# A change to a kernel

A Trainium2 kernel in raw Bass. Each change is traced through the code before it is run; then its result is given, and at the end why.

## The inputs

From the reference program:

~~~python
kernel_name = 'mk_conv_preact_d4_conv_nhwc128_r2_9071e2'
~~~

The reference program's inputs, by name, type and shape:

~~~text
x: float32 [16, 48, 48, 64]
L0_conv_Wf: float32 [64, 132]
L0_conv_bf: float32 [132]
L0_conv_k0: float32 [3, 3, 1, 64]
L0_conv_k1: float32 [5, 5, 1, 64]
L0_conv_k2: float32 [7, 7, 1, 64]
L0_conv_Wh: float32 [64, 64]
L0_conv_bh: float32 [64]
L0_conv_gamma: float32 [64]
L0_conv_beta: float32 [64]
L0_conv_Wp: float32 [64, 64]
L0_conv_bp: float32 [64]
L1_conv_ln_w: float32 [64]
L1_conv_ln_b: float32 [64]
L1_conv_w1: float32 [512, 64]
L1_conv_w2: float32 [64, 256]
L2_conv_A_kernel: float32 [64, 7, 7]
L2_conv_B_kernel: float32 [64, 7, 7]
L2_conv_gate_A_kernel: float32 [64, 7, 7]
L2_conv_gate_B_kernel: float32 [64, 7, 7]
L2_conv_W_out: float32 [64, 64]
L2_conv_b_out: float32 [64]
L3_conv_kernel: float32 [3, 3, 64, 64]
L3_conv_bias: float32 [64]
L3_conv_offset_w: float32 [3, 3, 64, 18]
L3_conv_offset_b: float32 [18]
~~~

## The kernel

This version passes the check below. Parts that the changes do not touch are left out, as marked.

~~~python
import concourse.bass as bass
from concourse import mybir
from collections import namedtuple
from contextlib import ExitStack
FP32 = mybir.dt.float32
BF16 = mybir.dt.bfloat16
I32 = mybir.dt.int32
U32 = mybir.dt.uint32
ALU = mybir.AluOpType
ACT = mybir.ActivationFunctionType
AX = mybir.AxisListType
B, H, W, C = 16, 48, 48, 64
HW = H * W
PITCH = W + 4
PP = PITCH + W
NR = H // 2
J = HW // 128
NG = C // 2
GN_N = 2.0 * HW
FP8_MAX = 448.0
ORG = 50
# ... lines 22 to 30 left out
TAB = (H + 1) * (W + 1)
# ... lines 32 to 34 left out
    def image(self, index):
        assert self.n in (0, self.per), (self.n, self.per)
        self.base, self.n = index * self.per, 0
# ... lines 38 to 43 left out
def bc(ap, shape, axis):
    return ap.unsqueeze(axis).to_broadcast(shape)
def sems(nc, ctx, names):
    handles = [nc.alloc_semaphore(name=n) for n in names.split()]
    def give_back():
        nc.clear_and_free_semaphores(handles)
        nc.all_engine_barrier()
    ctx.callback(give_back)
    return namedtuple("Semaphores", names)(*handles)
class Tensors:
    def __init__(self, nc, ctx, ins, out):
        def sb(name, shape, dt=FP32):
            return ctx.enter_context(nc.sbuf_tensor(name, shape, dt))
        self.ins, self.out = ins, out
        self.zl0 = nc.dram_tensor("zl0", (C, ZL0), FP32).ap()
        self.zl2 = nc.dram_tensor("zl2", (C, 3, ZL2), FP32).ap()
        self.q = nc.dram_tensor("q_all", (B, HW, C), FP32).ap()
        self.x1 = nc.dram_tensor("x1_all", (B, HW, C), FP32).ap()
        self.x2 = nc.dram_tensor("x2_all", (B, HW, C), FP32).ap()
        self.x3 = nc.dram_tensor("x3_all", (B, HW, C), FP32).ap()
        self.table = [nc.dram_tensor(f"corner_table{k}", (TAB, 4 * C), FP32).ap() for k in range(2)]
        self.ident = sb("ident", [128, 128])
# ... lines 66 to 78 left out
        self.wo = sb("wo", [C + 1, C])
        self.wk = sb("wk", [128, 4, C])
        self.wk5 = sb("wk5", [C + 1, C])
        self.wo_lr = sb("wo_lr", [128, 3, 18])
        self.wo_c = sb("wo_c", [C + 1, 3, 18])
# ... lines 84 to 87 left out
def apv(t, offset, dims):
    return bass.AP(t.tensor, t.offset + offset, dims)
def phase_prep(nc, T):
    I = T.ins
    with ExitStack() as ctx:
        def sb(name, shape, dt=FP32):
            return ctx.enter_context(nc.sbuf_tensor(name, shape, dt))
        S = sems(nc, ctx, "p_load p_taps p_const p_dve p_pe p_zero p_pad p_toep")
# ... lines 96 to 125 left out
        block = ctx.enter_context(nc.Block())
# ... lines 127 to 151 left out
        def _(sp):
# ... lines 153 to 160 left out
            for i in range(7):
                h = (i - 3) % H
                slot, par = ((h - (H - 4)) // 2) % (H // 2), h % 2
                for j in range(7):
                    p = par * PITCH + W - 1 - (j - 3) % W
                    src = I["L2_conv_A_kernel"][:, i, j:j + 1].rearrange("c j -> j c")
# ... lines 167 to 185 left out
        def _(pool):
# ... lines 187 to 196 left out
            nc.gpsimd.memset(T.ident[:, :], 0.0).then_inc(S.p_const, 1)
# ... lines 198 to 200 left out
            nc.gpsimd.affine_select(out=T.mirror[:, :], in_=T.mirror[:, :], compare_op=ALU.not_equal, fill=1.0,
                                    base=1 - W, pattern=[[1, PP]], channel_multiplier=1).then_inc(S.p_const, 1)
# ... lines 203 to 207 left out
            nc.gpsimd.affine_select(out=side[:, :], in_=side[:, :], compare_op=ALU.is_ge, fill=0.0,
                                    base=-PITCH, pattern=[[0, PP]], channel_multiplier=1).then_inc(S.p_const, 1)
# ... lines 210 to 212 left out
        def _(dve):
# ... lines 214 to 223 left out
            p0, p2 = z0[:, :].ap[0][0], z2[:, :, :].ap[0][0]
            for l, k in enumerate(KS0):
# ... lines 226 to 228 left out
                dst = apv(z0[:, :], ORG + r0 * PITCH - flip * pad, [[p0, C], [-PITCH, k], [flip, k]])
                v.tensor_copy(dst, kt[l][:, :, :])
            for s in range(3):
                tap = k2[:, s, :].rearrange("p (i j) -> p i j", j=7)
                r0 = s * ND2 + 5 - 3
                for ver, (j0, n, sh) in enumerate(((0, 0, 0), (0, 3, W), (4, 3, -W))):
                    dst = apv(z2[:, :, :], ver * ZL2 + ORG + r0 * PITCH + 3, [[p2, C], [PITCH, 7], [-1, 7]])
                    v.tensor_copy(dst, tap)
                    if n:
                        dst = apv(z2[:, :, :], ver * ZL2 + ORG + r0 * PITCH + 3 - j0 - sh, [[p2, C], [PITCH, 7], [-1, n]])
# ... lines 239 to 259 left out
            link(v.tensor_tensor(wb, wb, bc(sab[:, :], [128, 2, C], 2), ALU.mult))
# ... lines 261 to 286 left out
        def _(pe):
            pe.wait_ge(S.p_pe, 1)
            nc.tensor.matmul(ps[0:C, 0:C], cmean[:, :], T.wp[0:C, :], start=True, stop=True)
            nc.tensor.matmul(ps[0:C + 1, 128:128 + C], beta65[:, :], wpr[0:C, :], start=True, stop=True).then_inc(S.p_pe, 1)
            pe.wait_ge(S.p_pe, 3)
            for t in range(2):
                nc.tensor.transpose(psb[0:C, t, :], wab[:, t, :], T.identb[:, :])
                nc.tensor.transpose(psb[:, 2 + t, :], hm[:, t, :, :].rearrange("p a c -> p (a c)"), T.identb[:, :])
                nc.tensor.transpose(psb[0:C, 4 + t, :], parts[:, 2, t, :], T.identb[:, :])
                for k in range(3):
                    last = nc.tensor.transpose(psc[:, 2 * k + t, 0:C], parts2[:, k, 128 * t:128 * t + 128], T.identb[0:C, 0:C])
            last.then_inc(S.p_pe, 1)
class GroupNorm:
    def __init__(self, nc, ctx, T, np_, tiles, tag, sq=None):
        def sb(name, shape):
            return ctx.enter_context(nc.sbuf_tensor(tag + name, shape, FP32))
        self.nc, self.T, self.np_, self.tiles = nc, T, np_, tiles
        self.sq = sb("sq", [np_, tiles, C])[:, :, :] if sq is None else sq
        self.red = sb("red", [np_, 2 * C])
        self.ms = sb("ms", [np_, C])
        self.m2 = sb("m2", [np_, NG])
        self.rs = sb("rs", [np_, NG])
# ... lines 309 to 311 left out
        self.squared, self.reduced, self.summed, self.var, self.rstd = \
            [ctx.enter_context(nc.semaphore(tag + n)) for n in ("squared", "reduced", "summed", "var", "rstd")]
    def act_square(self, act, xs, n):
        act.wait_ge(self.reduced, n + 1)
        self.nc.scalar.activation(self.sq, xs, ACT.Square).then_inc(self.squared, 1)
    def pe_sum(self, pe, n):
        pe.wait_ge(self.reduced, n + 2)
        self.nc.tensor.matmul(self.ps[:, :], (self.T.onesp if self.np_ == PP else self.T.onesg)[:, :], self.red[:, :],
                              start=True, stop=True).then_inc(self.summed, 1)
    def pool_rstd(self, pool, n):
# ... lines 322 to 337 stand in the diff
        link(v.scalar_tensor_tensor(self.d[:, :].rearrange("p (g t) -> p g t", t=2), bc(mean, g2, 2), -1.0,
                                    bc(self.rs[:, :], g2, 2), ALU.mult, ALU.mult))
    def rows(self, ap):
        return bc(ap[:, :], [self.np_, self.tiles, C], 1)
def pair_dma(nc, eng, tile, dram, n, sem, load):
    for h, part in enumerate(halves(tile)):
        side = dram[bass.ds(n, 1), h, :, :, :].rearrange("a w r c -> (a w) r c")
        with nc.allow_non_contiguous_dma(reason="256-byte rows"):
            eng.dma_start(part, side).then_inc(sem, 16) if load else eng.dma_start(side, part).then_inc(sem, 16)
def phase_a(nc, T):
    xd = T.ins["x"].rearrange("b (r h) w c -> b h w r c", h=2)
    qd = T.q.rearrange("b (r h w) c -> b h w r c", h=2, w=W)
    with ExitStack() as ctx:
        def sb(name, shape, dt=FP32):
            return ctx.enter_context(nc.sbuf_tensor("a_" + name, shape, dt))
        QG, CG = 8, 6
        S = sems(nc, ctx, "a_x_in0 a_x_in1 a_x_used a_ones a_xn a_dve a_xt_full a_xt_free a_q_full a_c_full a_q_free a_c_free a_q_ready a_q_out0 a_q_out1")
        x_in, q_out = (S.a_x_in0, S.a_x_in1), (S.a_q_out0, S.a_q_out1)
        gn = GroupNorm(nc, ctx, T, PP, NR, "a_gn_")
        xs = sb("xs", [PP, 2, NR, C])
        xn = sb("xn", [PP, NR, C + 1])
# ... lines 359 to 364 left out
        block = ctx.enter_context(nc.Block())
        @block.sync
        def _(sp):
            def load(n, i, u):
                sp.wait_ge(S.a_x_used, n + 1)
                pair_dma(nc, sp, xs[:, u, :, :], xd, n, x_in[u], True)
# ... lines 371 to 386 left out
        def _(pool):
            nc.gpsimd.memset(xs[:, :, :, :], 0.0).then_inc(S.a_ones, 1)
            nc.gpsimd.memset(xm[:, :, :], 0.0)
            nc.gpsimd.memset(xn[:, :, C:C + 1], 1.0).then_inc(S.a_ones, 1)
            with pool.Fori(0, B) as n:
                gn.pool_rstd(pool, n)
        @block.scalar
        def _(act):
# ... lines 395 to 397 left out
            with act.Fori(0, B // 2) as i:
                for u in range(2):
# ... lines 400 to 402 left out
                    for g in range(NR // 4):
                        act.wait_ge(S.a_xt_full, n * (NR // 4) + g + 1)
                        nc.scalar.activation(xt[:, 4 * g:4 * g + 4, :], pst[g % 2][:, :, :], ACT.Copy)
                        for h in (0, PITCH):
                            dst = apv(xm[:, :, :], 4 * g * PP + h + W - 1, [list(xm[:, :, :].ap[0]), [PP, 4], [-1, W]])
                            last = nc.scalar.activation(dst, pst[g % 2][:, :, h:h + W], ACT.Copy)
                        last.then_inc(S.a_xt_free, 1)
                    for g in range(NR // QG):
                        act.wait_ge(S.a_q_full, n * (NR // QG) + g + 1)
                        nc.scalar.activation(qs[:, u, QG * g:QG * g + QG, :], psq[g][:, :, :], ACT.Copy).then_inc(S.a_q_free, 1)
# ... lines 413 to 415 left out
        def _(dve):
            link = Link(dve, S.a_dve, 5)
            dve.sem_inc(gn.reduced, 1)
# ... lines 419 to 421 left out
            with dve.Fori(0, B // 2) as i:
                for u in range(2):
# ... lines 424 to 428 left out
                    nc.vector.tensor_tensor(xn[:, :, 0:C], xn[:, :, 0:C], gn.rows(gn.d), ALU.add).then_inc(S.a_xn, 1)
                    dve.wait_ge(S.a_xn, n + 1)
                    dve.sem_inc(S.a_x_used, 1)
                    for g in range(NR // CG):
                        dve.wait_ge(S.a_c_full, n * (NR // CG) + g + 1)
                        dst = T.R[:, :, bass.ds(n * NR + CG * g, CG)].rearrange("p c r -> p r c")
                        nc.vector.tensor_copy(dst, psc[g % 2][:, :, :]).then_inc(S.a_c_free, 1)
        @block.tensor
        def _(pe):
# ... lines 438 to 458 left out
    for k, off in enumerate(range(-reach, reach + 1)):
        last = nc.tensor.matmul(ps, lhs_of(off), rhs_of(off), start=(k == 0), stop=(off == reach))
# ... lines 461 to 463 left out
def phase_b(nc, T):
# ... lines 465 to 467 left out
    with ExitStack() as ctx:
        def sb(name, shape, dt=FP32):
            return ctx.enter_context(nc.sbuf_tensor("b_" + name, shape, dt))
        S = sems(nc, ctx, "b_zero b_in0 b_c0 b_c1 b_c2 b_g0 b_g1 b_g2 b_acc b_dve b_t_free b_mean b_ctx b_mir "
                          "b_t_in0 b_t_in1 b_t_in2 b_t_in3")
# ... lines 473 to 483 left out
        block = ctx.enter_context(nc.Block())
# ... lines 485 to 494 left out
        def _(sp):
            def load(c, k):
                sp.wait_ge(S.b_t_free, c + 1)
                for hi in range(2):
                    src = bass.AP(T.zl0.tensor, T.zl0.offset + ORG + PITCH * (1 - hi) - (W - 1) + c * ZL0, [[1, W], [1, TL0]])
                    sp.dma_start(halves(tt[k])[hi][:, :], src).then_inc(t_in[k], 16)
            sp.wait_ge(S.b_zero, 2 + 3 * NS)
            with sp.Fori(0, C // NS) as i:
                for k in range(NS):
                    load(NS * i + k, k)
        @block.gpsimd
        def _(pool):
            for t in b0 + b1 + b2 + tt:
                v3 = t[:, :, :] if len(t.shape) == 3 else t[:, :]
                nc.gpsimd.memset(v3, 0.0).then_inc(S.b_zero, 1)
            pool.wait_ge(S.b_zero, 2 + 3 * NS)
            with pool.Fori(0, C // 2) as i:
                for k in range(2):
                    c = 2 * i + k
                    pool.wait_ge(S.b_c0, c + 1)
                    src = T.R[:, bass.ds(c, 1), :].rearrange("p a (b r) -> p (a b) r", b=B)
                    nc.gpsimd.tensor_copy(b0[k][:, :, mid], src).then_inc(S.b_in0, 1)
        @block.tensor
        def _(pe):
# ... lines 519 to 523 left out
            def body(c, k, on):
                for l in range(3):
# ... lines 526 to 535 left out
                    src = ((b0[kk % 2], b1[kk], b2[kk])[l])
# ... lines 537 to 591 left out
def phase_c(nc, T):
# ... lines 593 to 596 left out
    with ExitStack() as ctx:
        def sb(name, shape, dt=FP32):
            return ctx.enter_context(nc.sbuf_tensor("c_" + name, shape, dt))
        S = sems(nc, ctx, "c_in0 c_in1 c_ones c_cs c_cs_used c_t_full c_t_free c_gw c_gwc c_gwr c_m_full c_m_free c_xo c_sq "
                          "c_var c_rstd c_dve c_aug c_u_full c_u_free c_o_full c_o_free c_x1 c_out0 c_out1")
        cin, cout = (S.c_in0, S.c_in1), (S.c_out0, S.c_out1)
        xs = sb("xs", [PP, 2, NR, C])
# ... lines 604 to 615 left out
        psw = ctx.enter_context(nc.psum_tensor("c_psw", [PP, C], FP32))
        block = ctx.enter_context(nc.Block())
        GT, GM = NR // 4, NR // 8
# ... lines 619 to 643 left out
        def _(pool):
            nc.gpsimd.memset(xs[:, :, :, :], 0.0)
            nc.gpsimd.memset(gw[:, :], 0.0)
            nc.gpsimd.memset(qs[:, :, :, :], 0.0).then_inc(S.c_ones, 1)
            nc.gpsimd.memset(cs[:, :, 1:2], 1.0).then_inc(S.c_ones, 1)
            with pool.Fori(0, B) as n:
                pool.wait_ge(S.c_cs_used, n + 1)
                src = T.R[:, :, bass.ds(n * NR, NR)].rearrange("p c r -> p r c")
                nc.gpsimd.tensor_copy(cs[:, :, 0:1], src[:, :, C + 3:C + 4])
                nc.gpsimd.tensor_copy(cs[:, :, 2:C + 2], src[:, :, 0:C]).then_inc(S.c_cs, 1)
                pool.wait_ge(S.c_var, n + 1)
                nc.gpsimd.tensor_tensor(rs[:, :], s2[:, :], T.mhalf[0:PP, 0:NR], ALU.pow).then_inc(S.c_rstd, 1)
# ... lines 656 to 746 left out
        def sb(name, shape, dt=FP32):
            return ctx.enter_context(nc.sbuf_tensor("l_" + name, shape, dt))
        S = sems(nc, ctx, "l_in0 l_in1 l_dve l_xn l_sqh l_var l_rstd l_hq l_ht_full l_tr_free l_tr_full l_ab_full l_relu l_g "
                          "l_gq l_o_full l_o_free l_x2 l_out0 l_out1 l_v l_e l_vv")
        lin, lout = (S.l_in0, S.l_in1), (S.l_out0, S.l_out1)
        gn = GroupNorm(nc, ctx, T, 128, J, "l_gn_")
        F = 4 * C
        xs = sb("xs", [128, 2, J, C])
        xn = sb("xn", [128, J, C])
        ex = sb("ex", [128, J, C])
        hq = sb("hq", [128, J, 2, C], BF16)
        ht = sb("ht", [128, J, 128], BF16)
# ... lines 759 to 774 left out
        block = ctx.enter_context(nc.Block())
# ... lines 776 to 796 left out
        def _(pool):
            with pool.Fori(0, B) as n:
                gn.pool_rstd(pool, n)
                pool.wait_ge(S.l_var, n + 1)
                nc.gpsimd.tensor_tensor(rs[:, :], s2[:, :], T.mhalf[:, 0:J], ALU.pow).then_inc(S.l_rstd, 1)
# ... lines 802 to 917 left out
def phase_d0(nc, T):
    sd = T.x2.rearrange("b (r h w) c -> b h w r c", h=2, w=W)
    with ExitStack() as ctx:
        def sb(name, shape, dt=FP32):
            return ctx.enter_context(nc.sbuf_tensor("n_" + name, shape, dt))
        S = sems(nc, ctx, "n_in0 n_in1 n_used n_zero n_dve n_scaled n_done")
        x_in = (S.n_in0, S.n_in1)
        gn = GroupNorm(nc, ctx, T, PP, NR, "n_gn_")
        xs = sb("xs", [PP, 2, NR, C])
        xa = sb("xa", [PP, 2, NR, C])
        block = ctx.enter_context(nc.Block())
        @block.sync
        def _(sp):
            sp.wait_ge(S.n_zero, 1)
            with sp.Fori(0, B // 2) as i:
                for u in range(2):
                    sp.wait_ge(S.n_used, 2 * i + u + 1)
                    pair_dma(nc, sp, xs[:, u, :, :], sd, 2 * i + u, x_in[u], True)
        @block.gpsimd
        def _(pool):
            nc.gpsimd.memset(xs[:, :, :, :], 0.0).then_inc(S.n_zero, 1)
            with pool.Fori(0, B) as n:
                gn.pool_rstd(pool, n)
        @block.scalar
        def _(act):
            with act.Fori(0, B // 2) as i:
                for u in range(2):
                    act.wait_ge(x_in[u], 32 * (i + 1))
                    gn.act_square(act, xs[:, u, :, :], 2 * i + u)
        @block.vector
        def _(dve):
# ... lines 949 to 951 left out
            with dve.Fori(0, B // 2) as i:
                for u in range(2):
# ... lines 954 to 959 left out
                    dst = T.R[:, 0:C, bass.ds(n * NR, NR)].rearrange("p c r -> p r c")
                    nc.vector.tensor_tensor(dst, xa[:, u, :, :], gn.rows(gn.d), ALU.add).then_inc(S.n_done, 1)
        @block.tensor
        def _(pe):
            with pe.Fori(0, B) as n:
                gn.pe_sum(pe, n)
def phase_d(nc, T):
    HL, HRT = 2, 4
    WD = NR + HL + HRT
    AR = 4
    with ExitStack() as ctx:
        def sb(name, shape, dt=FP32):
            return ctx.enter_context(nc.sbuf_tensor("d_" + name, shape, dt))
        S = sems(nc, ctx, "d_zero d_t_in0 d_t_in1 d_t_used d_st d_conv d_ps_free d_e d_bt d_sp d_dve d_at d_ea d_h d_abs d_exp d_exp2")
# ... lines 974 to 980 left out
        at = sb("at", [PP, B, AR])
# ... lines 982 to 987 left out
        block = ctx.enter_context(nc.Block())
        @block.sync
        def _(sp):
            sp.wait_ge(S.d_zero, 2)
            with sp.Fori(0, C // 2) as i:
                for k in range(2):
                    c = 2 * i + k
                    sp.wait_ge(S.d_t_used, c + 1)
                    for hi in range(2):
                        for ver, w0, nw in ((0, 3, W - 6), (1, 0, 3), (2, W - 3, 3)):
                            src = bass.AP(T.zl2.tensor, T.zl2.offset + c * (3 * ZL2) + ver * ZL2 + ORG + PITCH * (1 - hi) - (W - 1) + w0,
                                          [[1, nw], [1, TL2]])
                            dst = halves(tt[k])[hi][w0:w0 + nw, :, :].rearrange("p s t -> p (s t)")
                            sp.dma_start(dst, src).then_inc(t_in[k], 16)
        @block.gpsimd
        def _(pool):
            for k in range(2):
                nc.gpsimd.memset(tt[k][:, :, :], 0.0).then_inc(S.d_zero, 1)
            with pool.Fori(0, C // 2) as i:
                for k in range(2):
                    c = 2 * i + k
                    pool.wait_ge(S.d_t_used, c + 1)
                    src = T.R[:, bass.ds(c, 1), :].rearrange("p a (b r) -> p (a b) r", b=B)
                    nc.gpsimd.tensor_copy(st[k][:, :, HL:HL + NR], src)
                    nc.gpsimd.tensor_copy(st[k][:, :, 0:HL], src[:, :, NR - HL:NR])
                    nc.gpsimd.tensor_copy(st[k][:, :, HL + NR:WD], src[:, :, 0:HRT]).then_inc(S.d_st, 1)
        @block.tensor
        def _(pe):
# ... lines 1016 to 1031 left out
        def _(act):
            with act.Fori(0, C // 2) as i:
                for k in range(2):
# ... lines 1035 to 1041 left out
                    nc.scalar.activation(e2[:, :, :], at[:, :, :], ACT.Exp, scale=-1.0).then_inc(S.d_ea, 1)
# ... lines 1043 to 1049 left out
        def _(dve):
# ... lines 1051 to 1054 left out
            with dve.Fori(0, C // 2) as i:
                for k in range(2):
# ... lines 1057 to 1062 left out
                    v.tensor_tensor(at[:, :, :], ea[k][:, :, :], ap, ALU.mult).then_inc(S.d_at, 1)
# ... lines 1064 to 1081 left out
                    rc = T.R[:, bass.ds(c, 1), :].rearrange("p a (b r) -> p (a b) r", b=B)
# ... lines 1083 to 1087 left out
def phase_e(nc, T):
    x2d = T.x2.rearrange("b (r h w) c -> b h w r c", h=2, w=W)
    x3d = T.x3.rearrange("b (r h w) c -> b h w r c", h=2, w=W)
    x3t = T.x3.rearrange("b (j p) c -> b p j c", p=128)
    outd = T.out.rearrange("b h w c -> b (h w) c").rearrange("b (j p) c -> b p j c", p=128)
    tab = [t.rearrange("(y x) k -> x y k", y=H + 1) for t in T.table]
    KK, PAD = 9, W
    NI = J * KK * 2
    NBUF = 2
    with ExitStack() as ctx:
# ... lines 1098 to 1106 stand in the diff
        gn = GroupNorm(nc, ctx, T, PP, NR, "e_gn_", sq=xn[:, :, 1, :])
        ht = sb("ht", [C + 1, NR, PP])
        xlr = sb("xlr", [128, PAD + HW + PAD])
# ... lines 1110 to 1117 stand in the diff
        cw = sb("cw", [128, 2, J, KK, 4])
        idf = sb("idf", [128, J, KK])
# ... lines 1120 to 1125 stand in the diff
        psx = [ctx.enter_context(nc.psum_tensor(f"e_psx{k}", [128, 512], FP32)) for k in range(2)]
        psv = [ctx.enter_context(nc.psum_tensor(f"e_psv{k}", [128, 4, 128], FP32)) for k in range(2)]
        psw = ctx.enter_context(nc.psum_tensor("e_psw", [128, 2, 128], FP32))
        pso = [ctx.enter_context(nc.psum_tensor(f"e_pso{k}", [128, 6, C], FP32)) for k in range(2)]
        block = ctx.enter_context(nc.Block())
        GT, GM = NR // 4, NR // 8
        XG = 2 * GT + GM + 1
# ... lines 1133 to 1140 stand in the diff
                pair_dma(nc, sp, xs[:, :, :], x3d, n, S.e_x3_out, False)
                sp.wait_ge(S.e_xn, n + 1)
                sp.sem_inc(S.e_sp_go, 1)
                for dy in range(2):
                    for dx in range(2):
                        for h, part in enumerate(halves(xn)):
                            y0 = h - dy + 1
                            dst = tab[nu][1 - dx:1 - dx + W, y0:y0 + 2 * NR - 1:2, (2 * dy + dx) * C:(2 * dy + dx + 1) * C]
                            with nc.allow_non_contiguous_dma(reason="256-byte rows"):
                                sp.dma_start(dst, part[:, :, 0, :]).then_inc(S.e_table, 16)
                sp.wait_ge(S.e_x3_out, 32 * (n + 1))
                sp.sem_inc(S.e_sp_go, 1)
                sp.wait_ge(S.e_table, 128 * (n + 1))
                sp.sem_inc(S.e_sp_go, 1)
                sp.sem_inc(S.e_sv, 1)
            def second(n):
                sp.wait_ge(S.e_ot, n + 1)
                sp.sem_inc(S.e_sp_go, 1)
                with nc.allow_non_contiguous_dma(reason="256-byte rows"):
                    sp.dma_start(outd[bass.ds(n, 1), :, :, :].rearrange("a p j c -> (a p) j c"), xr[:, :, :]).then_inc(S.e_out, 16)
            def residual(n):
                with nc.allow_non_contiguous_dma(reason="256-byte rows"):
                    sp.dma_start(xr[:, :, :], x3t[bass.ds(n, 1), :, :, :].rearrange("a p j c -> (a p) j c")).then_inc(S.e_xr_in, 16)
            sp.sem_inc(S.e_sv, 1)
            sp.wait_ge(S.e_zero, 1)
            def image(n, nu):
                first(n + 1, 1 - nu)
                second(n)
                sp.wait_ge(S.e_out, 16 * (n + 1))
                sp.sem_inc(S.e_sp_go, 1)
                residual(n + 1)
            first(0, 0)
            residual(0)
            with sp.Fori(0, B // 2 - 1) as i:
                for u in range(2):
                    image(2 * i + u, u)
            image(B - 2, 0)
            second(B - 1)
            sp.wait_ge(S.e_out, 16 * B)
        @block.gpsimd
        def _(pool):
            nc.gpsimd.memset(xs[:, :, :], 0.0)
            nc.gpsimd.memset(ht[:, :, :], 0.0)
            nc.gpsimd.memset(xlr[:, :], 0.0)
            nc.gpsimd.memset(xc[:, :], 0.0).then_inc(S.e_zero, 1)
            pool.wait_ge(S.e_zero, 1)
            nc.gpsimd.memset(xc[C:C + 1, :], 1.0)
            nc.gpsimd.memset(vt5[C:C + 1, :], 1.0).then_inc(S.e_zero, 1)
# ... lines 1189 to 1219 stand in the diff
                    image(2 * i + u, u, True)
            image(B - 2, 0, True)
            image(B - 1, 1, False)
        @block.tensor
        def _(pe):
# ... lines 1225 to 1279 stand in the diff
                    o = pso[(3 * nu + j // 6) % 2][:, j % 6, :]
                    for q in range(4):
                        nc.tensor.matmul(o, vt[:, q, :], T.wk[:, q, :], start=(q == 0), stop=False)
# ... lines 1283 to 1355 stand in the diff
            link(v.tensor_scalar(y, y, 0.5, MAGIC, ALU.subtract, ALU.add))
            link(v.tensor_scalar(y, y, MAGIC, None, ALU.subtract))
            link(v.scalar_tensor_tensor(x, y, -float(W), t, ALU.mult, ALU.add))
            for k in range(KK):
                link(v.tensor_scalar(grid[:, :, k, 0], y, float(k // 3 - 1), None, ALU.add))
# ... lines 1361 to 1368 stand in the diff
                    v.tensor_tensor(xs[:, 8 * g:8 * g + 8, :], xs[:, 8 * g:8 * g + 8, :],
# ... lines 1370 to 1383 stand in the diff
                v.tensor_tensor(P[0], off, grid[:, :, :, :], ALU.add).then_inc(S.e_t_free, 1)
                dve.wait_ge(S.e_t_free, (n + 1) * XG + 2)
                link(v.tensor_scalar(P[0], P[0], -1.0, float(H), ALU.max, ALU.min))
# ... lines 1387 to 1392 left out
                link(v.scalar_tensor_tensor(idf[:, :, :], fl[:, :, :, 0], float(W + 1), fl[:, :, :, 1], ALU.mult, ALU.add))
                link(v.tensor_scalar(idf[:, :, :], idf[:, :, :], float(W + 2), None, ALU.add))
                v.tensor_copy(idx[:, nu, :], idf[:, :, :].rearrange("p j k -> p (j k)")).then_inc(S.e_idx, 1)
# ... lines 1396 to 1428 stand in the diff
        phase_prep(nc, T)
        with nc.sbuf_tensor("region", [PP, C + 4, B * NR], FP32) as region:
            T.R = region
            phase_a(nc, T)
            phase_b(nc, T)
            phase_c(nc, T)
            phase_l1(nc, T)
            phase_d0(nc, T)
            phase_d(nc, T)
            phase_e(nc, T)
_INS = ['x', 'L0_conv_Wf', 'L0_conv_bf', 'L0_conv_k0', 'L0_conv_k1', 'L0_conv_k2', 'L0_conv_Wh', 'L0_conv_bh',
        'L0_conv_gamma', 'L0_conv_beta', 'L0_conv_Wp', 'L0_conv_bp', 'L1_conv_ln_w', 'L1_conv_ln_b', 'L1_conv_w1',
        'L1_conv_w2', 'L2_conv_A_kernel', 'L2_conv_B_kernel', 'L2_conv_gate_A_kernel', 'L2_conv_gate_B_kernel',
        'L2_conv_W_out', 'L2_conv_b_out', 'L3_conv_kernel', 'L3_conv_bias', 'L3_conv_offset_w', 'L3_conv_offset_b']
def kernel(**inputs):
# ... lines 1444 to 1448 left out
    arrays, ins = {}, {}
    for name in _INS:
        a = _np.ascontiguousarray(inputs[name])
        arrays[f"in_{name}"] = a
        ins[name] = nc.dram_tensor(f"in_{name}", a.shape, _mybir.dt.from_np(a.dtype), kind="ExternalInput").ap()
    out = nc.dram_tensor("out_0", (B, H, W, C), _mybir.dt.float32, kind="ExternalOutput").ap()
    build(nc, ins, out)
    r = _run(nc, [arrays], core_ids=[0])
    return r.results[0]["out_0"]
~~~

## The check

Each version is built for the chip and then run in the instruction-level simulator with its race detector on. The run must end, and the outputs must be finite and agree with the reference within bounds. A version can fail by a data race, a semaphore race, a deadlock, NaN or inf, wrong values, a read of memory that it has not written, or a refusal by the build. The simulator fills memory that was never written with NaN and refuses most reads of bytes that still belong to an earlier tile.

## Change 1, to the kernel above

~~~diff
--- before.py
+++ after.py
@@ -322,16 +322,25 @@
         pool.wait_ge(self.var, n + 1)
         self.nc.gpsimd.tensor_tensor(self.rs[:, :], self.m2[:, :], self.T.mhalf[0:self.np_, :], ALU.pow).then_inc(self.rstd, 1)
     def dve_stats(self, dve, link, xs, n):
+        self.dve_sums(dve, xs, n)
+        self.dve_var(dve, link, n)
+        self.dve_scale(dve, link, n)
+    def dve_sums(self, dve, xs, n):
         v = self.nc.vector
         v.tensor_reduce(self.red[:, 0:C], xs.rearrange("p j c -> p c j"), AX.X, ALU.add)
         dve.wait_ge(self.squared, n + 1)
         v.tensor_reduce(self.red[:, C:2 * C], self.sq.rearrange("p j c -> p c j"), AX.X, ALU.add).then_inc(self.reduced, 1)
+    def dve_var(self, dve, link, n):
+        v = self.nc.vector
         dve.wait_ge(self.summed, n + 1)
         link(v.tensor_reduce(self.ms[:, :], self.ps[:, :].rearrange("p (g t) -> p g t", t=2), AX.X, ALU.add))
         mean, sqm = self.ms[:, 0:NG], self.ms[:, NG:C]
         link(v.tensor_tensor(self.m2[:, :], mean, mean, ALU.mult))
         link(v.scalar_tensor_tensor(self.m2[:, :], self.m2[:, :], -1.0, sqm, ALU.mult, ALU.add))
         v.tensor_scalar(self.m2[:, :], self.m2[:, :], 0.0, 1e-5, ALU.max, ALU.add).then_inc(self.var, 1)
+    def dve_scale(self, dve, link, n):
+        v = self.nc.vector
+        mean = self.ms[:, 0:NG]
         dve.wait_ge(self.rstd, n + 1)
         g2 = [self.np_, NG, 2]
         v.tensor_copy(self.a[:, :].rearrange("p (g t) -> p g t", t=2), bc(self.rs[:, :], g2, 2))
@@ -1098,9 +1107,10 @@
         def sb(name, shape, dt=FP32):
             return ctx.enter_context(nc.sbuf_tensor("e_" + name, shape, dt))
         S = sems(nc, ctx, "e_x2_in e_x3_out e_xr_in e_table e_out e_zero e_dve e_hs e_hs_used e_t_full e_t_free e_m_full e_x3 e_xn "
-                          "e_idx e_idx_used e_w e_iota e_sv e_m_free e_xn2 "
-                          "e_g0 e_g1 e_vw e_v_full e_v_free e_o_full e_o_free e_ot e_xdup e_grid e_sp_go e_pool_go")
-        gin = (S.e_g0, S.e_g1)
+                          "e_idx e_idx_used e_w e_iota e_sv e_m_free "
+                          "e_add e_sum e_g0a e_g0b e_g1a e_g1b e_vw e_v_full e_v_free e_o_full e_o_free e_ot e_xdup e_grid e_sp_go e_pool_go")
+        gin = ((S.e_g0a, S.e_g0b), (S.e_g1a, S.e_g1b))
+        PARTS = ((0, 4), (4, KK))
         xs = T.R[:, C:C + 4, :].rearrange("p a n -> p (a n)").rearrange("p (r c) -> p r c", c=C)
         hs = sb("hs", [PP, NR, C + 1])
         xn = sb("xn", [PP, NR, 2, C])
@@ -1110,8 +1120,8 @@
         xc = sb("xc", [C + 1, PAD + HW + PAD])
         grid = sb("grid", [128, J, KK, 2])
         ti = sb("ti", [128, J], I32)
-        tf = sb("tf", [128, 3, J])
         pos = sb("pos", [128, J, KK, 2])
+        tf = pos.rearrange("p j k t -> p (j k t)")
         fl = sb("fl", [128, J, KK, 2])
         wf = sb("wf", [128, J, KK, 2])
         wm = pos
@@ -1120,6 +1130,7 @@
         idx = sb("idx", [128, 2, J * KK], U32)
         gb = [sb(f"gb{k}", [128, KK * 4, C]) for k in range(NBUF)]
         vw = sb("vw", [128, 4, KK, C])
+        sm = sb("sm", [128, KK, C])
         vt = sb("vt", [128, 4, 128])
         vt5 = sb("vt5", [C + 1, 128])
         xr = sb("xr", [128, J, C])
@@ -1133,8 +1144,6 @@
         @block.sync
         def _(sp):
             def first(n, nu):
-                sp.wait_ge(S.e_xn2, n + 1)
-                sp.sem_inc(S.e_sp_go, 1)
                 pair_dma(nc, sp, xs[:, :, :], x2d, n, S.e_x2_in, True)
                 sp.wait_ge(S.e_x3, n + 1)
                 sp.sem_inc(S.e_sp_go, 1)
@@ -1189,31 +1198,21 @@
             pool.wait_ge(S.e_zero, 2)
             nc.gpsimd.memset(hs[:, :, C:C + 1], 1.0).then_inc(S.e_zero, 1)
             nc.gpsimd.iota(ti[:, :], [[128, J]], base=0, channel_multiplier=1).then_inc(S.e_iota, 1)
-            def first(n):
-                pool.wait_ge(S.e_hs_used, n + 1)
-                pool.sem_inc(S.e_pool_go, 1)
-                src = T.R[:, 0:C, bass.ds(n * NR, NR)].rearrange("p c r -> p r c")
-                nc.gpsimd.tensor_copy(hs[:, :, 0:C], src).then_inc(S.e_hs, 1)
-            def gathers(n, nu, j0, j1):
-                for j in range(j0, j1):
-                    k = j % NBUF
-                    pool.wait_ge(S.e_vw, n * J + j + 1)
-                    pool.sem_inc(S.e_pool_go, 1)
-                    for q in range(KK):
-                        off = bass.IndirectOffsetOnAxis(ap=idx[:, nu, j * KK + q:j * KK + q + 1], axis=0)
-                        nc.gpsimd.indirect_dma_start(gb[k][:, 4 * q:4 * q + 4, :].rearrange("p a c -> p (a c)"), None, T.table[nu], off)\
-                            .then_inc(gin[k], 16)
             def image(n, nu, ahead):
-                if ahead:
-                    first(n + 1)
                 pool.wait_ge(S.e_idx, n + 1)
                 pool.wait_ge(S.e_sv, n + 2)
                 pool.sem_inc(S.e_pool_go, 1)
-                gathers(n, nu, 0, NBUF)
-                if ahead:
-                    gn.pool_rstd(pool, n + 1)
-                gathers(n, nu, NBUF, J)
-            first(0)
+                for j in range(J):
+                    k = j % NBUF
+                    for part, (q0, q1) in enumerate(PARTS):
+                        pool.wait_ge(S.e_vw, 2 * (n * J + j) + 1 + part)
+                        pool.sem_inc(S.e_pool_go, 1)
+                        for q in range(q0, q1):
+                            off = bass.IndirectOffsetOnAxis(ap=idx[:, nu, j * KK + q:j * KK + q + 1], axis=0)
+                            nc.gpsimd.indirect_dma_start(gb[k][:, 4 * q:4 * q + 4, :].rearrange("p a c -> p (a c)"), None, T.table[nu], off)\
+                                .then_inc(gin[k][part], 16)
+                    if ahead and j == 5:
+                        gn.pool_rstd(pool, n + 1)
             gn.pool_rstd(pool, 0)
             with pool.Fori(0, B // 2 - 1) as i:
                 for u in range(2):
@@ -1225,55 +1224,60 @@
             pe.sem_inc(S.e_hs_used, 1)
             pe.sem_inc(S.e_v_full, 2)
             pe.wait_ge(S.e_zero, 3)
-            def first(n):
-                x = [0]
-                def bank():
-                    pe.wait_ge(S.e_t_free, n * XG + (x[0] + 1 if x[0] else 2))
-                    x[0] += 1
-                    return psx[(x[0] - 1) % 2]
-                pe.wait_ge(S.e_hs, n + 1)
-                for g in range(GT):
-                    p = bank()
-                    for k in range(4):
-                        last = nc.tensor.transpose(p[0:C + 1, k * PP:(k + 1) * PP], hs[:, 4 * g + k, :], T.ident[0:PP, 0:PP])
-                    last.then_inc(S.e_t_full, 1)
-                pe.wait_ge(S.e_t_full, n * XG + GT)
-                pe.sem_inc(S.e_hs_used, 1)
-                pe.wait_ge(S.e_m_free, n + 1)
-                for g in range(GM):
-                    p = bank()
-                    for k in range(8):
-                        last = nc.tensor.matmul(p[0:PP, k * C:(k + 1) * C], ht[:, 8 * g + k, :], T.wo[:, :], start=True, stop=True)
-                    last.then_inc(S.e_t_full, 1)
-                gn.pe_sum(pe, n)
-                pe.wait_ge(S.e_xdup, n + 1)
-                for g in range(GT):
-                    p = bank()
-                    for k in range(4):
-                        last = nc.tensor.transpose(p[:, k * PP:(k + 1) * PP], xn[:, 4 * g + k, :, :].rearrange("p a c -> p (a c)"), T.ident[0:PP, 0:PP])
-                    last.then_inc(S.e_t_full, 1)
-                p = bank()
-                pe.wait_ge(S.e_m_full, n + 1)
-                for j in range(J):
-                    o = p[:, 18 * j:18 * j + 18]
-                    for dy in range(3):
-                        t0 = PAD + 128 * j + (dy - 1) * W
-                        kc = C + 1 if dy == 1 else C
-                        nc.tensor.matmul(o, xlr[:, t0:t0 + 128], T.wo_lr[:, dy, :], start=(dy == 0), stop=False)
-                        last = nc.tensor.matmul(o, xc[0:kc, t0:t0 + 128], T.wo_c[0:kc, dy, :], start=False, stop=(dy == 2))
-                last.then_inc(S.e_t_full, 1)
-            def second(n, nu):
+            def piece(n, j):
+                def bank(x):
+                    pe.wait_ge(S.e_t_free, n * XG + (x + 1 if x else 2))
+                    return psx[x % 2]
+                if j < 2:
+                    if j == 0:
+                        pe.wait_ge(S.e_hs, n + 1)
+                    for g in range(GT // 2 * j, GT // 2 * (j + 1)):
+                        p = bank(g)
+                        for k in range(4):
+                            last = nc.tensor.transpose(p[0:C + 1, k * PP:(k + 1) * PP], hs[:, 4 * g + k, :], T.ident[0:PP, 0:PP])
+                        last.then_inc(S.e_t_full, 1)
+                if j == 2:
+                    pe.wait_ge(S.e_t_full, n * XG + GT)
+                    pe.sem_inc(S.e_hs_used, 1)
+                    pe.wait_ge(S.e_m_free, n + 1)
+                    for g in range(GM):
+                        p = bank(GT + g)
+                        for k in range(8):
+                            last = nc.tensor.matmul(p[0:PP, k * C:(k + 1) * C], ht[:, 8 * g + k, :], T.wo[:, :], start=True, stop=True)
+                        last.then_inc(S.e_t_full, 1)
+                    gn.pe_sum(pe, n)
+                if j == 7:
+                    pe.wait_ge(S.e_xdup, n + 1)
+                    for g in range(GT):
+                        p = bank(GT + GM + g)
+                        for k in range(4):
+                            last = nc.tensor.transpose(p[:, k * PP:(k + 1) * PP], xn[:, 4 * g + k, :, :].rearrange("p a c -> p (a c)"), T.ident[0:PP, 0:PP])
+                        last.then_inc(S.e_t_full, 1)
+                if 8 <= j < 16:
+                    if j == 8:
+                        bank(XG - 1)
+                        pe.wait_ge(S.e_m_full, n + 1)
+                    for t in range(J * (j - 8) // 8, J * (j - 7) // 8):
+                        o = psx[(XG - 1) % 2][:, 18 * t:18 * t + 18]
+                        for dy in range(3):
+                            t0 = PAD + 128 * t + (dy - 1) * W
+                            kc = C + 1 if dy == 1 else C
+                            nc.tensor.matmul(o, xlr[:, t0:t0 + 128], T.wo_lr[:, dy, :], start=(dy == 0), stop=False)
+                            last = nc.tensor.matmul(o, xc[0:kc, t0:t0 + 128], T.wo_c[0:kc, dy, :], start=False, stop=(dy == 2))
+                    if j == 15:
+                        last.then_inc(S.e_t_full, 1)
+            def image(n, nu, ahead):
                 for j in range(J):
                     k = j % 2
-                    pe.wait_ge(S.e_vw, n * J + j + NBUF + 1)
+                    pe.wait_ge(S.e_sum, n * J + j + 1)
                     pe.wait_ge(S.e_v_free, n * J + j + 1)
                     for q in range(5):
                         nq = min(2, KK - 2 * q)
-                        for corner in range(4):
-                            dst = psv[k][:, q, :] if q < 4 else psw[0:C, k, :]
-                            last = nc.tensor.matmul(dst, vw[:, corner, 2 * q:2 * q + nq, :].rearrange("p a c -> p (a c)"),
-                                                    T.ident[:, :], start=(corner == 0), stop=(corner == 3))
+                        dst = psv[k][:, q, :] if q < 4 else psw[0:C, k, :]
+                        last = nc.tensor.transpose(dst, sm[:, 2 * q:2 * q + nq, :].rearrange("p a c -> p (a c)"), T.ident[:, :])
                     last.then_inc(S.e_v_full, 1)
+                    if ahead:
+                        piece(n + 1, j)
                     pe.wait_ge(S.e_v_free, n * J + j + 3)
                     if j % 6 == 0:
                         pe.wait_ge(S.e_o_free, n * (J // 6) + j // 6 + 1)
@@ -1283,73 +1287,76 @@
                     last = nc.tensor.matmul(o, vt5[:, :], T.wk5[:, :], start=False, stop=True)
                     if j % 6 == 5:
                         last.then_inc(S.e_o_full, 1)
-            first(0)
+            for j in range(J):
+                piece(0, j)
             with pe.Fori(0, B // 2 - 1) as i:
                 for u in range(2):
-                    first(2 * i + u + 1)
-                    second(2 * i + u, u)
-            first(B - 1)
-            second(B - 2, 0)
-            second(B - 1, 1)
+                    image(2 * i + u, u, True)
+            image(B - 2, 0, True)
+            image(B - 1, 1, False)
         @block.scalar
         def _(act):
             act.sem_inc(S.e_t_free, 2)
             act.sem_inc(S.e_v_free, 2)
             act.wait_ge(S.e_zero, 3)
-            def first(n):
-                x = 0
-                for g in range(GT):
-                    act.wait_ge(S.e_t_full, n * XG + x + 1)
-                    for h in (0, PITCH):
-                        dst = apv(ht[:, :, :], 4 * g * PP + h + W - 1, [list(ht[:, :, :].ap[0]), [PP, 4], [-1, W]])
-                        src = psx[x % 2][0:C + 1, 0:4 * PP].rearrange("p (t w) -> p t w", w=PP)[:, :, h:h + W]
-                        last = nc.scalar.activation(dst, src, ACT.Copy)
-                    last.then_inc(S.e_t_free, 1)
-                    x += 1
-                act.wait_ge(S.e_t_free, n * XG + GT + 2)
-                act.sem_inc(S.e_m_free, 1)
-                act.wait_ge(S.e_x3, n + 1)
-                gn.act_square(act, xs[:, :, :], n)
-                x += GM
-                for g in range(GT):
-                    act.wait_ge(S.e_t_full, n * XG + x + 1)
-                    for h in range(2):
-                        def at(t, p0, shift, w0, w1):
-                            v = t[p0:p0 + C, :]
-                            return apv(v, PAD + 4 * g * 2 * W + h * W + w0 + shift, [list(v.ap[0]), [2 * W, 4], [1, w1 - w0]])
-                        def got(p0, w0, w1):
-                            return psx[x % 2][p0:p0 + C, 0:4 * PP].rearrange("p (t w) -> p t w", w=PP)[:, :, h * PITCH + w0:h * PITCH + w1]
-                        nc.scalar.activation(at(xc, 0, 0, 0, W), got(0, 0, W), ACT.Copy)
-                        nc.scalar.activation(at(xlr, 0, 1, 0, W - 1), got(0, 0, W - 1), ACT.Copy)
-                        last = nc.scalar.activation(at(xlr, C, -1, 1, W), got(C, 1, W), ACT.Copy)
-                    last.then_inc(S.e_t_free, 1)
-                    x += 1
-                act.wait_ge(S.e_t_free, n * XG + x + 2)
-                act.sem_inc(S.e_m_full, 1)
-            def second(n, nu):
+            def piece(n, j):
+                if j == 0:
+                    act.wait_ge(S.e_hs_used, n + 1)
+                    src = T.R[:, 0:C, bass.ds(n * NR, NR)].rearrange("p c r -> p r c")
+                    nc.scalar.activation(hs[:, :, 0:C], src, ACT.Copy).then_inc(S.e_hs, 1)
+                if j < 2:
+                    for x in range(GT // 2 * j, GT // 2 * (j + 1)):
+                        act.wait_ge(S.e_t_full, n * XG + x + 1)
+                        for h in (0, PITCH):
+                            dst = apv(ht[:, :, :], 4 * x * PP + h + W - 1, [list(ht[:, :, :].ap[0]), [PP, 4], [-1, W]])
+                            src = psx[x % 2][0:C + 1, 0:4 * PP].rearrange("p (t w) -> p t w", w=PP)[:, :, h:h + W]
+                            last = nc.scalar.activation(dst, src, ACT.Copy)
+                        last.then_inc(S.e_t_free, 1)
+                if j == 2:
+                    act.wait_ge(S.e_t_free, n * XG + GT + 2)
+                    act.sem_inc(S.e_m_free, 1)
+                    act.wait_ge(S.e_x3, n + 1)
+                    gn.act_square(act, xs[:, :, :], n)
+                if j == 7:
+                    for g in range(GT):
+                        x = GT + GM + g
+                        act.wait_ge(S.e_t_full, n * XG + x + 1)
+                        for h in range(2):
+                            def at(t, p0, shift, w0, w1):
+                                v = t[p0:p0 + C, :]
+                                return apv(v, PAD + 4 * g * 2 * W + h * W + w0 + shift, [list(v.ap[0]), [2 * W, 4], [1, w1 - w0]])
+                            def got(p0, w0, w1):
+                                return psx[x % 2][p0:p0 + C, 0:4 * PP].rearrange("p (t w) -> p t w", w=PP)[:, :, h * PITCH + w0:h * PITCH + w1]
+                            nc.scalar.activation(at(xc, 0, 0, 0, W), got(0, 0, W), ACT.Copy)
+                            nc.scalar.activation(at(xlr, 0, 1, 0, W - 1), got(0, 0, W - 1), ACT.Copy)
+                            last = nc.scalar.activation(at(xlr, C, -1, 1, W), got(C, 1, W), ACT.Copy)
+                        last.then_inc(S.e_t_free, 1)
+                    act.wait_ge(S.e_t_free, n * XG + XG + 1)
+                    act.sem_inc(S.e_m_full, 1)
+            def image(n, nu, ahead):
                 for j in range(J):
                     k = j % 2
                     act.wait_ge(S.e_v_full, n * J + j + 3)
                     nc.scalar.activation(vt[:, :, :], psv[k][:, :, :], ACT.Copy)
                     nc.scalar.activation(vt5[0:C, :], psw[0:C, k, :], ACT.Copy).then_inc(S.e_v_free, 1)
-            first(0)
+                    if ahead:
+                        piece(n + 1, j)
+            for j in range(J):
+                piece(0, j)
             with act.Fori(0, B // 2 - 1) as i:
                 for u in range(2):
-                    first(2 * i + u + 1)
-                    second(2 * i + u, u)
-            first(B - 1)
-            second(B - 2, 0)
-            second(B - 1, 1)
+                    image(2 * i + u, u, True)
+            image(B - 2, 0, True)
+            image(B - 1, 1, False)
         @block.vector
         def _(dve):
             v = nc.vector
             link = Link(dve, S.e_grid, 0)
             dve.sem_inc(gn.reduced, 1)
-            dve.sem_inc(S.e_xn2, 1)
-            dve.sem_inc(S.e_vw, NBUF)
+            dve.sem_inc(S.e_vw, 2 * NBUF)
             dve.sem_inc(S.e_o_free, 2)
             dve.wait_ge(S.e_iota, 1)
-            t, y, x = (tf[:, k, :] for k in range(3))
+            t, y, x = (tf[:, k * J:(k + 1) * J] for k in range(3))
             MAGIC = 1.5 * 2.0 ** 23
             link(v.tensor_copy(t, ti[:, :]))
             link(v.tensor_scalar(y, t, 0.5, 1.0 / W, ALU.add, ALU.mult))
@@ -1361,8 +1368,19 @@
                 link(v.tensor_scalar(grid[:, :, k, 1], x, float(k % 3 - 1), None, ALU.add))
             dve.wait_ge(S.e_zero, 3)
             link = Link(dve, S.e_dve, 18)
-            def first(n, nu):
-                link.image(n)
+            def piece(n, nu, j):
+                if j == 2:
+                    link.image(n)
+                    x3(n)
+                    gn.dve_sums(dve, xs[:, :, :], n)
+                if j == 3:
+                    gn.dve_var(dve, link, n)
+                if j == 6:
+                    gn.dve_scale(dve, link, n)
+                    normalise(n)
+                if j == 15:
+                    places(n, nu)
+            def x3(n):
                 dve.wait_ge(S.e_x2_in, 32 * (n + 1))
                 for g in range(GM):
                     dve.wait_ge(S.e_t_full, n * XG + GT + g + 1)
@@ -1370,14 +1388,13 @@
                                     psx[(GT + g) % 2][0:PP, :].rearrange("p (k c) -> p k c", c=C), ALU.add).then_inc(S.e_t_free, 1)
                 dve.wait_ge(S.e_t_free, n * XG + GT + GM + 2)
                 dve.sem_inc(S.e_x3, 1)
-                gn.dve_stats(dve, link, xs[:, :, :], n)
+            def normalise(n):
                 dve.wait_ge(S.e_sv, n + 1)
                 link(v.tensor_tensor(xn[:, :, 0, :], xs[:, :, :], gn.rows(gn.a), ALU.mult))
                 v.tensor_tensor(xn[:, :, 0, :], xn[:, :, 0, :], gn.rows(gn.d), ALU.add).then_inc(S.e_xn, 1)
                 dve.wait_ge(S.e_xn, n + 1)
                 v.tensor_copy(xn[:, :, 1, :], xn[:, :, 0, :]).then_inc(S.e_xdup, 1)
-                dve.wait_ge(S.e_x3_out, 32 * (n + 1))
-                dve.sem_inc(S.e_xn2, 1)
+            def places(n, nu):
                 dve.wait_ge(S.e_t_full, (n + 1) * XG)
                 off = psx[(XG - 1) % 2][:, 0:NI].rearrange("p (j k t) -> p j k t", j=J, t=2)
                 P = [a[:, :, :, :] for a in (pos, fl, wf, wm)]
@@ -1396,33 +1413,41 @@
                 for c, (a, b) in enumerate(((3, 3), (3, 2), (2, 3), (2, 2))):
                     last = v.tensor_tensor(cw[:, nu, :, :, c], (0, 0, wf, wm)[a][:, :, :, 0], (0, 0, wf, wm)[b][:, :, :, 1], ALU.mult)
                     link(last)
-            def second(n, nu, out_only=False):
-                dve.wait_ge(S.e_xr_in, 16 * (n + 1))
+            def image(n, nu, ahead):
                 for j in range(J):
                     k = j % NBUF
-                    dve.wait_ge(gin[k], (n * (J // NBUF) + j // NBUF + 1) * KK * 16)
+                    for part, (k0, k1) in enumerate(PARTS):
+                        dve.wait_ge(gin[k][part], (n * (J // NBUF) + j // NBUF + 1) * (k1 - k0) * 16)
+                        w = cw[:, nu, j, k0:k1, :]
+                        dst = vw[:, :, k0:k1, :].rearrange("p a k c -> p k a c")
+                        v.tensor_tensor(dst, gb[k][:, 4 * k0:4 * k1, :].rearrange("p (k a) c -> p k a c", a=4),
+                                        bc(w, [128, k1 - k0, 4, C], 3), ALU.mult).then_inc(S.e_vw, 1)
+                    dve.wait_ge(S.e_vw, 2 * (n * J + j + NBUF + 1))
+                    v.tensor_tensor(vw[:, 0:2, :, :], vw[:, 0:2, :, :], vw[:, 2:4, :, :], ALU.add).then_inc(S.e_add, 1)
                     dve.wait_ge(S.e_v_full, n * J + j + 2)
-                    w = cw[:, nu, j, :, :].rearrange("p k c -> p (k c)")
-                    dst = vw[:, :, :, :].rearrange("p a k c -> p k a c")
-                    v.tensor_tensor(dst, gb[k][:, :, :].rearrange("p (k a) c -> p k a c", a=4),
-                                    bc(w, [128, 4 * KK, C], 2).rearrange("p (k a) c -> p k a c", a=4), ALU.mult).then_inc(S.e_vw, 1)
+                    dve.wait_ge(S.e_add, n * J + j + 1)
+                    v.tensor_tensor(sm[:, :, :], vw[:, 0, :, :], vw[:, 1, :, :], ALU.add).then_inc(S.e_sum, 1)
+                    dve.wait_ge(S.e_sum, n * J + j + 1)
                     if j % 6 == 0 and j:
                         result(n, nu, j // 6 - 1)
+                    if ahead:
+                        piece(n + 1, 1 - nu, j)
                 result(n, nu, J // 6 - 1)
                 dve.sem_inc(S.e_ot, 1)
             def result(n, nu, m):
+                if m == 0:
+                    dve.wait_ge(S.e_xr_in, 16 * (n + 1))
                 dve.wait_ge(S.e_o_full, n * (J // 6) + m + 1)
                 v.tensor_tensor(xr[:, 6 * m:6 * m + 6, :], xr[:, 6 * m:6 * m + 6, :], pso[(3 * nu + m) % 2][:, :, :], ALU.add)\
                     .then_inc(S.e_o_free, 1)
                 dve.wait_ge(S.e_o_free, n * (J // 6) + m + 3)
-            first(0, 0)
+            for j in range(J):
+                piece(0, 0, j)
             with dve.Fori(0, B // 2 - 1) as i:
                 for u in range(2):
-                    first(2 * i + u + 1, 1 - u)
-                    second(2 * i + u, u)
-            first(B - 1, 1)
-            second(B - 2, 0)
-            second(B - 1, 1)
+                    image(2 * i + u, u, True)
+            image(B - 2, 0, True)
+            image(B - 1, 1, False)
 def build(nc, ins, out):
     with ExitStack() as ctx:
         T = Tensors(nc, ctx, ins, out)
~~~

### Trace

1. Hunks in order.
- `dve_stats` is split into `dve_sums`, `dve_var`, `dve_scale`, in the same order.
- The `e_xn2`, `e_g0`, `e_g1` semaphores leave; `e_add`, `e_sum` and four `e_g..` enter. `tf` becomes a view of `pos`; `sm` [128,9,64] is new.
- SP drops the `e_xn2` wait before loading xs.
- Pool loses the hs copy; gathers go in parts of 4 and 5; rstd comes after j=5.
- PE, ACT and DVE cut `first` into `piece(n, j)`, interleaved with the gather loop. PE transposes `sm` instead of accumulating four corners.
- `e_xr_in` wait moves into `result`, m=0.

Constants: J=18, NR=24, GT=6, GM=3, XG=16, PP=100, KK=9.

2. Split of dve_stats. `mean` is redefined in `dve_scale` from `self.ms`, which `dve_var` wrote through `link`. Nothing writes `ms`, `m2` or `rs` between j=3 and j=6. For Link, `link.image(n)` is called at j=2, before the first link of `dve_var` at j=3. Every linked call of the old `first` is still made once, so 18 per image stays, and its assert sees 0 or 18.

3. tf over pos. `t, y, x` take elements 0:18, 18:36, 36:54 of the 324 in `pos`. They are last read by the linked grid instructions; `pos` is first written in `places(0)`, later on DVE. No clobber. `pos.rearrange` is called on the tensor handle itself, a form the language offers.

4. Space. sm adds 2304 B, tf removes 216 B: +2088 B. Phase e adds up to about 98368 B, and the region 68*384*4 = 104448 B, so 202816 B before T's persistent tensors. Against about 208 KiB, about 10,000 B remain. The printed T tensors ident, wo, wk, wk5, wo_lr, wo_c take about 2.5 KB; others are left out, so the total cannot be formed. Some risk stays.

5. Is xs overwritten too early without `e_xn2`? The load for n comes after `first(n-1)`, which waited `e_xn` ≥ n, `e_x3_out` ≥ 32n and `e_table` ≥ 128n. The DVE multiply reading xs is linked before the `e_xn` add; ACT's Square reached DVE through `squared` before that. For n=0, `e_zero` ≥ 1 covers the memset. The removed wait was redundant given SP's order.

6. xn. Plane 0 in `normalise(n)` waits `e_sv` ≥ n+1; the start gives 1 and each `first` adds one after `e_table`, so table DMAs of n-1 are done. PE reads of n-1 ended before `places(n-1)` passed `e_t_full`. Plane 1 is also gn.sq: ACT writes it at j=2 of the next image, after it waited `e_t_full` on all xn transposes. Both are covered.

7. hs on ACT. `e_hs_used` starts at 1 and PE adds one in piece 2 after `e_t_full` ≥ n*16+6. ACT waits n+1, writes columns 0:64, raises `e_hs`; PE waits n+1. Column 64 was set before `e_zero` 3, awaited by ACT and PE. ACT reading and writing SBUF with three-dimensional patterns is legal.

8. psx ring. `bank(x)` waits n*16+x+1, or n*16+2 for x=0. With start 2, x=7 needs uses 0..5 released: right for two banks. Can DVE's release of 6 stand in for ACT's of 5? PE waits `e_m_free`, raised after `e_t_free` ≥ n*16+8, all six released. Uses 9..14 belong to ACT after DVE's 6..8: `xdup` follows DVE's wait for n*16+11. Use 15: `m_full` follows n*16+17, i.e. fifteen releases. So each threshold is met by determined increments.

9. Offset matmuls in pieces 8..15: ranges 0-2, 2-4, 4-6, 6-9, 9-11, 11-13, 13-15, 15-18 cover 18. They use psx[1], each 18-column group complete before the next start. A `first_mm` clears bits, not data, so finished groups survive, as the Trainium skill's PSUM page states. No other use of psx[1] falls between; the interleaved v and o matmuls use other tensors. The increment sits on the last matmul; the Trainium skill's TensorE page says matmuls complete in order.

10. Gathers. `e_vw` starts at 4. Pool for j, part waits 2(nJ+j)+1+part: j=0 asks 1, 2; j=2 part 0 asks 5, the first multiply of j=0; part 1 asks 6. DVE waits 64 or 80 per use: j=0 of n=0 gives 64/80, j=17 gives 9*64/9*80. The next round on one semaphore is issued only after DVE consumed the earlier one, so no partial counts mix.

11. vw and sm. Multiplies write vw after the previous `e_sum` wait, so both adds of j-1 are over. The add waits `e_vw` ≥ 4+2(nJ+j+1), exactly both parts. The second add waits `e_add` ≥ nJ+j+1, and `e_v_full` ≥ nJ+j+2, meaning transposes through j-1 are finished: sm may be rewritten. PE waits `e_sum` ≥ nJ+j+1. Values: corners 0+2 and 1+3, then summed. Patterns: k, a, c with w broadcast on c, three free dimensions. sm[:, 8:9] gives 64 rows in `psw[0:C]`, fp32 to fp32.

12. vt and psv. ACT copies j at `e_v_full` ≥ nJ+j+3, after PE's vt matmuls of j-1 in PE order; PE waits `e_v_free` nJ+j+3 before reading vt. The piece between touches neither.

13. Cycles? At j=2 PE waits m_free (ACT, after v_full of j=2, already raised), then `reduced`; DVE sums need `squared`, ACT needs `e_x3` from DVE, which needs PE's GM matmuls and x2_in from SP. SP reaches `first(n+1)` after `e_out` of n-1, raised from the end of image n-1. At j=3 DVE needs `v_full` of j=2 and `summed`. At j=6 DVE waits rstd: Pool issues it after j=5 gathers, which need `e_vw` of j=3; var comes at piece 3. Pool's j=6 gathers, needed before piece 6, follow rstd. `result` m=0 needs `e_xr_in`, issued by SP before `first(n+1)`, and o_full of j=5. At j=7 PE waits xdup from piece 6; at 15 DVE waits PE's final piece, which needs only `e_sum` 15 and ACT's piece 7. No cycle.

14. Buffers per parity. `places(n+1, 1-nu)` writes idx and cw of the other half; gathers of n-1 were all consumed. Table writes of n+1 follow `e_xn` ≥ n+2, raised at j=6 of image n, again after n-1. The last image has ahead False; rstd runs for 0..15, sixteen times.

15. Weighing. No fault was found. The riskiest new access is the rewriting of `sm` beside PE's transposes, closed by `dve.wait_ge(S.e_v_full, n * J + j + 2)`. The residue is the SBUF total and `pos.rearrange` at build time. The forecast is a pass.

Verdict before the run: it passes the check (chance of passing: 83 in 100).

### Result

The version passed the check.

## Why change 1 passed

A near version deadlocked:

~~~text
DeadlockException: Deadlock detected!
simulate(): machine quiescent with 9 timeline(s) still parked — deadlock:
  Core 0: DVE waits for PL, PL waits for DVE.
  The program has branches, so an instruction said to be still to come may never run.
  Core 0: DVE is stuck at I-6681 (TensorCopy, kernel.py:353): e_gn_rstd (Sem145) is 1 and must be >= 2. PL I-1532 (TensorTensor, kernel.py:339) would add 1, but comes 21 instructions after I-1499, where PL is stuck; 2 more instructions would add to it.
[cut]
~~~

From that version to this one (the hunks that bear on the fault; 8 others are left out):

~~~diff
--- before.py
+++ after.py
@@ -339,8 +323,14 @@
         self.nc.gpsimd.tensor_tensor(self.rs[:, :], self.m2[:, :], self.T.mhalf[0:self.np_, :], ALU.pow).then_inc(self.rstd, 1)
     def dve_stats(self, dve, link, xs, n):
+        self.dve_sums(dve, xs, n)
+        self.dve_var(dve, link, n)
+        self.dve_scale(dve, link, n)
+    def dve_sums(self, dve, xs, n):
         v = self.nc.vector
         v.tensor_reduce(self.red[:, 0:C], xs.rearrange("p j c -> p c j"), AX.X, ALU.add)
         dve.wait_ge(self.squared, n + 1)
         v.tensor_reduce(self.red[:, C:2 * C], self.sq.rearrange("p j c -> p c j"), AX.X, ALU.add).then_inc(self.reduced, 1)
+    def dve_var(self, dve, link, n):
+        v = self.nc.vector
         dve.wait_ge(self.summed, n + 1)
         link(v.tensor_reduce(self.ms[:, :], self.ps[:, :].rearrange("p (g t) -> p g t", t=2), AX.X, ALU.add))
@@ -349,4 +339,7 @@
         link(v.scalar_tensor_tensor(self.m2[:, :], self.m2[:, :], -1.0, sqm, ALU.mult, ALU.add))
         v.tensor_scalar(self.m2[:, :], self.m2[:, :], 0.0, 1e-5, ALU.max, ALU.add).then_inc(self.var, 1)
+    def dve_scale(self, dve, link, n):
+        v = self.nc.vector
+        mean = self.ms[:, 0:NG]
         dve.wait_ge(self.rstd, n + 1)
         g2 = [self.np_, NG, 2]
@@ -1382,8 +1373,11 @@
                     link.image(n)
                     x3(n)
-                    gn.dve_stats(dve, link, xs[:, :, :], n)
+                    gn.dve_sums(dve, xs[:, :, :], n)
+                if j == 3:
+                    gn.dve_var(dve, link, n)
                 if j == 6:
+                    gn.dve_scale(dve, link, n)
                     normalise(n)
-                if j == 14:
+                if j == 15:
                     places(n, nu)
             def x3(n):
~~~

The place most easily broken is the GroupNorm exchange between DVE and Pool, now inside the gather loop. Pool issues `gn.pool_rstd(pool, n + 1)` only after the gathers of j=5. Those wait on `pool.wait_ge(S.e_vw, 2 * (n * J + j) + 1 + part)`, which for n=0, j=5 means 11 and 12. `e_vw` starts at 4 and gains 2 per DVE trip.

The near version called the whole `gn.dve_stats(...)` at j=2, so DVE waited for rstd with `e_vw` at 4+6=10. Pool needs 11 before it can reach rstd, and DVE raises 11 only in trip 3. That is a cycle. The message matches: `e_gn_rstd` "is 1 and must be >= 2", so DVE wants image 1, and the Pool instruction that would add lies after I-1499, where Pool is stuck. That I-1499 is the `e_vw` wait for 11 is likely; its semaphore is not printed.

Here `if j == 6:` guards `gn.dve_scale(dve, link, n)`, which holds the rstd wait. `dve_var` runs at j=3, when `e_vw` is already 12, so Pool can issue all j=5 gathers and then rstd, whose own wait on `var` is met. DVE even consumes the j=6 gathers, issued after rstd, before it waits. The deciding rule, a cycle of waits, comes from the code and the message.

On a chip. No chip run of this version is shown, and a pass in the simulator leaves that open.

The trace in hindsight. The forecast was right, and step 13 decided it: rstd follows the j=5 gathers, "which need e_vw of j=3", and var comes at piece 3. One clause there is false: PE's final piece "needs only `e_sum` 15 and ACT's piece 7". Before it, PE also passes `pe.wait_ge(S.e_v_free, n * J + j + 1)`, nJ+16 at j=15, and nJ+17 in trip 14, plus the `e_o_free` wait at j=12. ACT's copies and DVE's earlier `result` meet these, so no cycle arises. Step 2 also says that nothing writes `rs` between j=3 and j=6. That is false: Pool's `gn.pool_rstd(pool, n + 1)` writes `rs` there, after `var` is raised at piece 3 and before `dve_scale` at piece 6. The write is the wanted one, and `dve.wait_ge(self.rstd, n + 1)` orders it before DVE's read. The other recounts hold. Step 4's doubt about space and the doubt about `pos.rearrange` are settled by the pass. Steps 2 and 4 leaned on left-out lines, the Link class and the remaining persistent tensors.

To carry over. When one engine's stages are interleaved into a loop that feeds another engine, compute the counter value at which each cross-engine wait is reached, and check that the partner can get to its matching increment with only that value.
